# A change to a kernel

A Trainium2 kernel in raw Bass. Each change is traced through the code before it is run; then its result is given, and at the end why.

## The inputs

The reference program's inputs, by name, type and shape:

~~~text
L0_attn_x: float32 [4, 512, 128]
L0_attn_Wq: float32 [128, 128]
L0_attn_Wk: float32 [8, 128]
L0_attn_Wv: float32 [8, 128]
L0_attn_Wf: float32 [128, 128]
L0_attn_bf: float32 [128]
L0_ffn_gate_kernel: float32 [128, 16]
L0_ffn_gate_bias: float32 [16]
L0_ffn_w_gate: float32 [16, 128, 64]
L0_ffn_w_up: float32 [16, 128, 64]
L0_ffn_w_down: float32 [16, 64, 128]
L0_ffn_sw_gate: float32 [128, 128]
L0_ffn_sw_up: float32 [128, 128]
L0_ffn_sw_down: float32 [128, 128]
~~~

## The kernel

This version passes the check below. Parts that the changes do not touch are left out, as marked.

~~~python
from contextlib import ExitStack
import concourse.bass as bass
from concourse import mybir
ALU = mybir.AluOpType
ACT = mybir.ActivationFunctionType
AX = mybir.AxisListType
F32 = mybir.dt.float32
F32R = mybir.dt.float32r
P = 128
NB, SEQ, D = 4, 512, 128
NT = SEQ // P
E, M = 16, 64
CH = E * M // P + 1
NP2 = CH - 1
GROUPS, TOP_GROUPS, TOP_K, ROUTE_SCALE = 4, 2, 4, 2.5
# ... lines 16 to 22 stand in the diff
G4 = 4
NG = NB * G4
B32, B64 = SEQ // 32, SEQ // 64
W32, W64 = 96, 128
# ... lines 27 to 32 stand in the diff
PASS = NB * CH
SLOTS = PASS + DOWN_LAG
FFN1, ATTN, FFN2 = 0, 1, 2
# ... lines 36 to 65 stand in the diff
XA_STATS = {(FFN1, 22): 0, (FFN1, 30): 1, (ATTN, 1): 2, (ATTN, 5): 3}
XA_NORM = {(FFN1, 23): 0, (FFN1, 31): 1, (ATTN, 2): 2, (ATTN, 6): 3}
XA_COLUMNS = {(FFN1, 25): 0, (ATTN, 0): 1, (ATTN, 4): 2, (ATTN, 8): 3}
Q_PROJ = {(FFN1, 26): 0, (ATTN, 1): 1, (ATTN, 5): 2, (ATTN, 9): 3}
KV_PROJ = {(FFN1, 27): 0, (ATTN, 1): 1, (ATTN, 5): 2, (ATTN, 9): 3}
# ... lines 71 to 77 stand in the diff
    return max(0, DEEP - 1 - DOWN_LAG + (n + 1) // 2 - n)
def chunks(kind, s, lag):
    if kind == ATTN:
        return []
    first = PASS if kind == FFN2 else 0
    def slot(n):
        return n - first + lag + (extra(n) if lag and kind == FFN1 else 0)
# ... lines 85 to 91 stand in the diff
        def sb(name, shape, dt=F32):
            return ctx.enter_context(nc.sbuf_tensor(name, shape, dt))
        def ps(name, shape):
            return ctx.enter_context(nc.psum_tensor(name, shape, F32))
        def sem(name):
            return ctx.enter_context(nc.semaphore(name))
        X = sb("X", [P, NB, NT, D])
        wg_hi, wg_lo = sb("wg_hi", [P, CH * P], F32R), sb("wg_lo", [P, CH * P], F32R)
        wu_hi, wu_lo = sb("wu_hi", [P, CH * P], F32R), sb("wu_lo", [P, CH * P], F32R)
        wd_sb = sb("wd_sb", [P, CH * D])
        gk_raw = sb("gk_raw", [P, E])
        gk_parts = sb("gk_parts", [P, 2, E], F32R)
# ... lines 104 to 112 stand in the diff
        zeros = sb("zeros", [2 * PARTS, 2 * PAD])
        stats, mv = sb("stats", [P, NT, 6]), sb("mv", [P, NT, 2])
        var_eps, rstd, shift = sb("var_eps", [P, NT]), sb("rstd", [P, NT]), sb("shift", [P, NT])
        xn = sb("xn", [P, NT, D])
        xt_hi, xt_lo = sb("xt_hi", [P, 2, SEQ], F32R), sb("xt_lo", [P, 2, SEQ], F32R)
        r_exp, r_logit_lo, r_logit = sb("r_exp", [P, NT, E]), sb("r_logit_lo", [P, NT, E]), sb("r_logit", [P, NT, E])
        r_den, r_score, r_choice = sb("r_den", [P, NT, E]), sb("r_score", [P, NT, E]), sb("r_choice", [P, NT, E])
# ... lines 120 to 129 left out
        comb = sb("comb", [P, NT, 32])
        comb_t = sb("comb_t", [E, SEQ])
# ... lines 132 to 141 left out
        v_one = sb("v_one", [P, 2, B64, 32])
# ... lines 143 to 149 left out
        max_t = sb("max_t", [P, 2, 32])
        probs = sb("probs", [P, 2, 4, SEQ])
# ... lines 152 to 158 stand in the diff
        def ring_at(n):
            return raw[:, (n - RING) * SEQ:(n - RING + 1) * SEQ] if RING <= n < DEEP else ring[:, n % RING]
        pG, pU = ps("pG", [P, 2, SEQ]), ps("pU", [P, 2, SEQ])
        pY = ps("pY", [P, 2, SEQ])
        p0, p1 = ps("p0", [P, SEQ]), ps("p1", [P, SEQ])
        comb_dram = nc.dram_tensor("comb_dram", (2, E, SEQ), F32, kind="Internal").ap()
        q_dram = nc.dram_tensor("q_dram", (2, NH, PARTS, SEQ), F32, kind="Internal").ap()
# ... lines 166 to 170 left out
        x_in = [sem(f"x_in{b}") for b in range(NB)]
        wg_in, wu_in, wd_in = ([sem(f"{w}_in{i}") for i in range(3)] for w in ("wg", "wu", "wd"))
        ident_in_done, gk_in, route_in, attn_w_in, out_done = (
            sem(n) for n in ("ident_in_done", "gk_in", "route_in", "attn_w_in", "out_done"))
        rows_moved, rows_in, pads_in = sem("rows_moved"), sem("rows_in"), sem("pads_in")
        zeroed, diag_zeroed, pads_zeroed, v_zeroed, warm = (
            sem(n) for n in ("zeroed", "diag_zeroed", "pads_zeroed", "v_zeroed", "warm"))
# ... lines 178 to 184 stand in the diff
        logits_psum, logits_lo_done, logits_done = sem("logits_psum"), sem("logits_lo_done"), sem("logits_done")
        gate_exp_done, route_step = sem("gate_exp_done"), sem("route_step")
        comb_psum, comb_t_done, comb_stored = sem("comb_psum"), sem("comb_t_done"), sem("comb_stored")
        c_in = [sem(f"c_in{e}") for e in range(CRING)]
        g_psum, u_psum, silu_done, gu_done = sem("g_psum"), sem("u_psum"), sem("silu_done"), sem("gu_done")
        hid_done, down_done = sem("hid_done"), sem("down_done")
        y_copied, y_back, x_added = sem("y_copied"), sem("y_back"), sem("x_added")
        astats_done, amv_done, aeps_done, arstd_done, acentred_done, axn_done = (
            sem(n) for n in ("astats_done", "amv_done", "aeps_done", "arstd_done", "acentred_done", "axn_done"))
        xa_psum, xa_hi_done, xa_lo_done = sem("xa_psum"), sem("xa_hi_done"), sem("xa_lo_done")
        q_psum, q_hi_done, q_lo_done = sem("q_psum"), sem("q_hi_done"), sem("q_lo_done")
        kv_psum, k_hi_done, k_lo_done, v_cols_done, v_psum, v_done = (
            sem(n) for n in ("kv_psum", "k_hi_done", "k_lo_done", "v_cols_done", "v_psum", "v_done"))
        q_stored, k_stored = sem("q_stored"), sem("k_stored")
        q_stage_in, q_rep_done = sem("q_stage_in"), sem("q_rep_done")
        k_diag_in = [sem(f"k_diag_in{i}") for i in range(2)]
        q_t_in = [sem(f"q_t_in{i}") for i in range(2)]
        m_in = [sem(f"m_in{i}") for i in range(2)]
        k_t_in = [sem(f"k_t_in{i}") for i in range(G4)]
        s_psum, max_done, m_hi_done, m_lo_done, m_t_done = (
            sem(n) for n in ("s_psum", "max_done", "m_hi_done", "m_lo_done", "m_t_done"))
        st_psum, exp_done, pv_psum, o_copied, back_psum = (
            sem(n) for n in ("st_psum", "exp_done", "pv_psum", "o_copied", "back_psum"))
        o_inv_done, o_norm_done, ot_psum, ot_copied, attn_psum, attn_added = (
            sem(n) for n in ("o_inv_done", "o_norm_done", "ot_psum", "ot_copied", "attn_psum", "attn_added"))
        def wait(eng, s, n):
            if n > 0:
                eng.wait_ge(s, n)
# ... lines 213 to 216 left out
        def _(sp):
            x_t = x.rearrange("(u t p) d -> u p t d", p=P, t=NT)
            out_t = out.rearrange("(u t p) d -> u p t d", p=P, t=NT)
            sp.dma_start(X[:, 0], x_t[0]).then_inc(x_in[0], 16)
            sp.dma_start(gk_raw[:], gk).then_inc(gk_in, 16)
            sp.dma_start(ident[:], ident_in).then_inc(ident_in_done, 16)
            for i in range(3):
                sp.dma_start(third(wg_raw, i), third(wg, i)).then_inc(wg_in[i], 16)
                sp.dma_start(third(wu_raw, i), third(wu, i)).then_inc(wu_in[i], 16)
            sp.dma_start(gbias_sb[:], gbias).then_inc(route_in, 16)
            sp.dma_start(tri[:], tri_in).then_inc(route_in, 16)
            sp.dma_start(X[:, 1], x_t[1]).then_inc(x_in[1], 16)
            for i in range(3):
                sp.dma_start(third(wd_sb, i), third(wd, i)).then_inc(wd_in[i], 16)
            for b in (2, 3):
                sp.dma_start(X[:, b], x_t[b]).then_inc(x_in[b], 16)
            def combine_weights(r):
                sp.wait_ge(comb_t_done, r + 1)
                sp.dma_start(comb_dram[r % 2], comb_t[:]).then_inc(comb_stored, 16)
                sp.wait_ge(comb_stored, 16 * (r + 1))
                for e in range(NP2):
                    if r > 0:
                        sp.wait_ge(hid_done, hids(CH * (r - 1) + e))
                    sp.dma_start(c_all[:, e], comb_dram[r % 2, 2 * e:2 * e + 2].unsqueeze(0)
                                 .to_broadcast([M, 2, SEQ])).then_inc(c_in[e], 16)
            def store_q(a):
# ... lines 243 to 247 left out
                sp.dma_start(dst[:, 0:HD], q_hi[:].bitcast(F32)).then_inc(q_stored, 16)
                sp.dma_start(dst[:, HD:2 * HD], q_hi[:].bitcast(F32)).then_inc(q_stored, 16)
                sp.wait_ge(q_lo_done, a + 1)
                sp.dma_start(dst[:, 2 * HD:3 * HD], q_lo[:].bitcast(F32)).then_inc(q_stored, 16)
            def store_k(a):
                dst = k_dram[a % 2, :, PAD:PAD + SEQ]
                if a >= 2:
                    sp.wait_ge(k_t_in[G4 - 1], 16 * (a - 1))
                sp.wait_ge(k_hi_done, a + 1)
                sp.dma_start(dst[0:HD], k_hi[:].bitcast(F32)).then_inc(k_stored, 16)
                sp.dma_start(dst[2 * HD:3 * HD], k_hi[:].bitcast(F32)).then_inc(k_stored, 16)
                sp.wait_ge(k_lo_done, a + 1)
                sp.dma_start(dst[HD:2 * HD], k_lo[:].bitcast(F32)).then_inc(k_stored, 16)
            def load_k_diag(a, h):
                sp.wait_ge(k_stored, 48 * (a + 1))
                if a > 0:
                    sp.wait_ge(s_psum, 2 * (G4 * (a - 1) + 2 * h + 2))
# ... lines 265 to 268 left out
            def load_q_stage(a):
                sp.wait_ge(q_stored, 48 * (a + 1))
                wait(sp, q_rep_done, 2 * a)
                rows = q_dram[a % 2].rearrange("(c j) r t -> j r c t", j=4)
                for j in range(4):
                    sp.dma_start(q_stage[PARTS * j:PARTS * (j + 1)].bitcast(F32), rows[j]).then_inc(q_stage_in, 16)
# ... lines 275 to 281 left out
            def load_k_t(a, g):
                sp.wait_ge(k_stored, 48 * (a + 1))
                if a > 0:
                    sp.wait_ge(st_psum, 4 * (G4 * (a - 1) + g + 1))
                sp.dma_start(k_t[0:PARTS, 2 * g:2 * g + 2].bitcast(F32),
                             windows(k_dram[a % 2], P * g, 2, 64, W64)).then_inc(k_t_in[g], 16)
            def store_out(b):
                sp.wait_ge(x_added, NB + b + 1)
                sp.dma_start(out_t[b], X[:, b]).then_inc(out_done, 16)
# ... lines 291 to 298 stand in the diff
            sp.dma_start(mask32_dram, mask32_in).then_inc(rows_moved, 16)
            sp.wait_ge(rows_moved, 4 * 16)
            sp.wait_ge(pads_zeroed, 1)
            k_all = k_dram.rearrange("u r t -> (u r) t")
            sp.dma_start(windows(k_all, 0, 2, PAD + SEQ, PAD), zeros[:].rearrange("p (s k) -> p s k", s=2))\
                .then_inc(pads_in, 16)
            for kind, lo, hi in ((0, 0, 1), (1, 1, B64 - 1), (2, B64 - 1, B64)):
                sp.dma_start(k_t[PARTS:KQ, lo:hi].bitcast(F32),
                             krows_dram[:, kind:kind + 1].to_broadcast([KQ - PARTS, hi - lo, W64])).then_inc(rows_in, 16)
            for h in range(2):
                sp.dma_start(q_t[PARTS:KQ - 2, h].bitcast(F32).rearrange("p n (b q) -> p (n b) q", q=64),
                             qrows_dram.unsqueeze(1).to_broadcast([KQ - 2 - PARTS, 2 * NH, 64])).then_inc(rows_in, 16)
            sp.wait_ge(diag_zeroed, 1)
            sp.dma_start(q_rep[4 * PARTS:P].bitcast(F32).rearrange("p h b c q -> p (h b c) q"),
                         eye32_dram.unsqueeze(1).to_broadcast([32, 4 * B32, 32])).then_inc(rows_in, 16)
            for h in range(2):
                rows = k_diag[4 * PARTS:P, h].bitcast(F32).rearrange("p b j k -> p (b j) k")
# ... lines 316 to 365 left out
            for h in range(2):
                sp.wait_ge(x_added, UNITS + h)
                tiles = slice(h * NT // 2, (h + 1) * NT // 2)
                sp.dma_start(out_t[NB - 1][:, tiles], X[:, NB - 1, tiles]).then_inc(out_done, 16)
            sp.wait_ge(out_done, 16 * (NB + 1))
        @block.gpsimd
        def _(pool):
            pool.memset(half[:], -0.5).then_inc(zeroed, 1)
            pool.memset(r_masked[:], PICKED).then_inc(zeroed, 1)
            pool.memset(comb[:], 0.0).then_inc(zeroed, 1)
            def rstd_of(r):
                pool.wait_ge(eps_done, r + 1)
                wait(pool, xn_done, NT * r)
                pool.tensor_tensor(rstd[:], var_eps[:], half[:], ALU.pow).then_inc(rstd_done, 1)
            def normalize_attention(a):
                pool.wait_ge(aeps_done, a + 1)
                pool.tensor_tensor(arstd[:], avar_eps[:], half[:], ALU.pow).then_inc(arstd_done, 1)
                wait(pool, xa_psum, a)
                pool.tensor_tensor(axn[:], X[:, a], amv[:, :, 0:1].to_broadcast([P, NT, D]), ALU.subtract)\
                    .then_inc(acentred_done, 1)
                pool.wait_ge(acentred_done, a + 1)
                pool.tensor_tensor(axn[:], axn[:], arstd[:].unsqueeze(2).to_broadcast([P, NT, D]), ALU.mult)\
                    .then_inc(axn_done, 1)
            def hid(n):
                pool.wait_ge(gu_done, n + 1)
# ... lines 391 to 396 stand in the diff
                for part in range(2):
                    pool.dma_start(q_t[KQ - 2 + part:KQ - 1 + part, n % 2].bitcast(F32)
                                   .rearrange("p h t -> p (h t)").rearrange("p (r q) -> p r q", q=32),
                                   max_t[part:P:2, n % 2]).then_inc(m_in[n % 2], 16)
            def spread_q(a, h):
                pool.wait_ge(q_stage_in, 64 * (a + 1))
                if a > 0:
                    pool.wait_ge(s_psum, 2 * (G4 * (a - 1) + 2 * h + 2))
# ... lines 405 to 409 left out
            pool.memset(zeros[:], 0.0).then_inc(pads_zeroed, 1)
            pool.memset(k_diag[:].bitcast(F32), 0.0).then_inc(diag_zeroed, 1)
            pool.memset(v_one[:], 0.0).then_inc(zeroed, 1)
            pool.wait_ge(zeroed, 4)
            pool.memset(v_one[:, :, :, HD:HD + 1], 1.0).then_inc(zeroed, 1)
            for slot in TIMELINE:
                kind, t = slot
                if slot in X_STATS:
                    rstd_of(X_STATS[slot])
# ... lines 419 to 428 stand in the diff
        def _(act):
            def normalize(r):
                act.wait_ge(shift_done, r + 1)
                wait(act, xt_psum, r)
                for t in range(NT if r > 0 else NT // 2):
                    act.activation(xn[:, t], X[:, r % NB, t], ACT.Identity, bias=shift[:, t:t + 1],
                                   scale=rstd[:, t:t + 1]).then_inc(xn_done, 1)
            def columns_hi(r):
                act.wait_ge(xt_psum, r + 1)
                wait(act, u_psum, CH * (r - 1))
                act.activation(xt_hi[:, r % 2], p0[:], ACT.Copy).then_inc(xt_hi_done, 1)
            def logits_lo(r):
                act.wait_ge(logits_psum, r + 1)
                act.activation(r_logit_lo[:], p0[:, 0:NT * 2 * E].rearrange("p (t h e) -> p t h e", t=NT, h=2)
                               [:, :, 1, :], ACT.Copy).then_inc(logits_lo_done, 1)
            def gate_exp(r):
                act.wait_ge(logits_done, r + 1)
                act.activation(r_exp[:], r_logit[:], ACT.Exp, scale=-1.0).then_inc(gate_exp_done, 1)
# ... lines 447 to 453 stand in the diff
                    act.wait_ge(w_lo_dve, 6)
                elif n >= DEEP:
                    act.wait_ge(down_done, n - (DEEP if n < DEEP + RING else RING) + 1)
                act.activation(ring_at(n), pG[:, n % 2], ACT.Silu).then_inc(silu_done, 1)
            def copy_y(u):
                act.wait_ge(down_done, CH * (u + 1))
# ... lines 460 to 470 stand in the diff
                act.wait_ge(xa_psum, a + 1)
                wait(act, kv_psum, a)
                act.activation(xa_hi[:], p0[:], ACT.Copy).then_inc(xa_hi_done, 1)
            def q_high(a):
                act.wait_ge(q_psum, a + 1)
                wait(act, q_stored, 48 * a)
                act.activation(q_hi[:], p0[:], ACT.Copy).then_inc(q_hi_done, 1)
            def kv_high(a):
                act.wait_ge(kv_psum, a + 1)
                wait(act, k_stored, 48 * a)
                act.activation(k_hi[:], p0[0:HD, :], ACT.Copy).then_inc(k_hi_done, 1)
                wait(act, v_psum, a)
                act.activation(v_cols[32:64, PAD:PAD + SEQ], p0[32:64, :], ACT.Copy).then_inc(v_cols_done, 1)
            def exps(n, i):
                act.wait_ge(st_psum, 4 * n + i + 1)
                wait(act, pv_psum, n - 1)
                if n == 0 and i == 0:
                    act.wait_ge(down_done, DEEP)
                act.activation(probs[:, n % 2, i], pU[:, i % 2], ACT.Exp).then_inc(exp_done, 1)
            def copy_o(n):
                act.wait_ge(pv_psum, n + 1)
# ... lines 492 to 502 stand in the diff
                act.wait_ge(wg_in[i], 16)
                act.activation(third(wg_hi, i), third(wg_raw, i), ACT.Copy).then_inc(w_hi_done, 1)
                act.wait_ge(wu_in[i], 16)
                act.activation(third(wu_hi, i), third(wu_raw, i), ACT.Copy).then_inc(w_hi_done, 1)
# ... lines 507 to 514 left out
            for slot in TIMELINE:
# ... lines 516 to 526 left out
                if slot in X_COLUMNS:
                    columns_hi(X_COLUMNS[slot])
                if slot in LOGITS:
                    logits_lo(LOGITS[slot])
                    gate_exp(LOGITS[slot])
                if kind == ATTN and 0 <= t - 2 < NG:
                    exps(t - 2, 0)
# ... lines 534 to 544 stand in the diff
                    kv_high(KV_PROJ[slot])
                if slot in COMB:
                    combine_columns(COMB[slot])
            for h in range(2):
                cols = slice(h * SEQ // 2, (h + 1) * SEQ // 2)
                act.wait_ge(down_done, CH * UNITS)
                act.wait_ge(y_back, UNITS - 1)
                act.activation(y_sb[:, cols], pY[:, (UNITS - 1) % 2, cols], ACT.Copy).then_inc(y_copied, 1)
        @block.vector
        def _(dve):
            def layernorm(r):
# ... lines 556 to 562 stand in the diff
                wait(dve, shift_done, r)
                for t in range(NT):
                    dve.bn_aggr(mv[:, t], stats[:, t]).then_inc(mv_done, 1)
                dve.wait_ge(mv_done, NT * (r + 1))
                wait(dve, rstd_done, r)
                dve.tensor_scalar(var_eps[:], mv[:, :, 1], EPS, None, ALU.add).then_inc(eps_done, 1)
# ... lines 569 to 572 left out
            def attention_layernorm(a):
                dve.wait_ge(x_added, a + 1)
                for t in range(NT):
                    dve.bn_stats(astats[:, t], X[:, a, t]).then_inc(astats_done, 1)
                dve.wait_ge(astats_done, NT * (a + 1))
                wait(dve, axn_done, a)
                for t in range(NT):
                    dve.bn_aggr(amv[:, t], astats[:, t]).then_inc(amv_done, 1)
                dve.wait_ge(amv_done, NT * (a + 1))
                dve.tensor_scalar(avar_eps[:], amv[:, :, 1], EPS, None, ALU.add).then_inc(aeps_done, 1)
# ... lines 583 to 586 left out
            def sum_logits(r):
                dve.wait_ge(logits_lo_done, r + 1)
                dve.tensor_tensor(r_logit[:], p0[:, 0:NT * 2 * E].rearrange("p (t h e) -> p t h e", t=NT, h=2)
                                  [:, :, 0, :], r_logit_lo[:], ALU.add).then_inc(logits_done, 1)
            def route(run, k):
# ... lines 592 to 648 left out
                elif k == 21:
                    wait(dve, comb_psum, run)
# ... lines 651 to 657 left out
            def add_ffn(u):
                dve.wait_ge(y_back, u + 1)
                slab = X[:, u % NB].rearrange("p t d -> p (t d)")
                dve.scalar_tensor_tensor(slab, p1[:], 0.5, slab, ALU.mult, ALU.add).then_inc(x_added, 1)
            def attention_weights_lo():
                dve.wait_ge(attn_hi_done, 1)
# ... lines 664 to 672 stand in the diff
            def q_low(a):
                dve.wait_ge(q_hi_done, a + 1)
                dve.tensor_tensor(q_lo[:], p0[:], q_hi[:].bitcast(F32), ALU.subtract).then_inc(q_lo_done, 1)
            def k_low(a):
                dve.wait_ge(v_cols_done, a + 1)
                dve.tensor_tensor(k_lo[:], p0[0:HD, :], k_hi[:].bitcast(F32), ALU.subtract).then_inc(k_lo_done, 1)
            def v_rows(a):
                dve.wait_ge(v_psum, a + 1)
                wait(dve, pv_psum, G4 * (a - 1))
                dve.tensor_copy(v_one[:, a % 2, :, 0:HD], p0[:, 0:B64 * 32].rearrange("p (i d) -> p i d", d=32)
                                [:, :, 0:HD]).then_inc(v_done, 1)
            def negated_max(n, h):
                dve.wait_ge(s_psum, 2 * n + h + 1)
                wait(dve, m_lo_done, n)
# ... lines 687 to 689 left out
            def max_columns(n):
                dve.wait_ge(max_done, 2 * n + 2)
                wait(dve, m_t_done, n)
# ... lines 693 to 697 left out
                wait(dve, m_in[n % 2], 32 * (n // 2))
                dve.transpose(max_t[:, n % 2], max_parts[:].rearrange("p j b h -> p (j b h)")).then_inc(m_t_done, 1)
            def output_rows(n):
                back = pY[:, 1].rearrange("p (s r) -> p s r", r=32)
                dve.wait_ge(back_psum, n + 1)
                dve.reciprocal(o_inv[:], back[:, :, HD]).then_inc(o_inv_done, 1)
                dve.wait_ge(o_inv_done, n + 1)
# ... lines 705 to 714 stand in the diff
            layernorm(0)
            def weights_lo(i):
                dve.wait_ge(w_hi_done, 2 * i + 1)
                dve.tensor_tensor(third(wg_lo, i), third(wg_raw, i), third(wg_hi, i).bitcast(F32), ALU.subtract)\
                    .then_inc(w_lo_dve, 1)
                dve.wait_ge(w_hi_done, 2 * i + 2)
                dve.tensor_tensor(third(wu_lo, i), third(wu_raw, i), third(wu_hi, i).bitcast(F32), ALU.subtract)\
# ... lines 722 to 733 left out
            sum_logits(0)
            dve.wait_ge(zeroed, 3)
# ... lines 736 to 742 stand in the diff
                for n in chunks(kind, t, 0):
# ... lines 744 to 750 stand in the diff
                if slot in X_COLUMNS:
                    columns_lo(X_COLUMNS[slot])
                if slot in LOGITS:
# ... lines 754 to 760 stand in the diff
                if slot in XA_COLUMNS:
                    attention_columns_lo(XA_COLUMNS[slot])
                if slot in Q_PROJ:
                    q_low(Q_PROJ[slot])
                if kind == ATTN and 0 <= t - 4 < NG:
                    output_rows(t - 4)
                if kind == ATTN and t < NG:
                    negated_max(t, 1)
                    max_columns(t)
                if slot in KV_PROJ:
                    k_low(KV_PROJ[slot])
                if slot == (FFN1, 29):
# ... lines 773 to 780 stand in the diff
                dve.scalar_tensor_tensor(tiles, (p0, p1)[h][:, 0:SEQ // 2], 0.5, tiles, ALU.mult, ALU.add)\
                    .then_inc(x_added, 1)
        @block.tensor
        def _(pe):
            def three(dst, w_hi, w_lo, x_hi, x_lo):
                pe.matmul(dst, w_hi, x_hi, start=True, stop=False)
                pe.matmul(dst, w_lo, x_hi, start=False, stop=False)
                return pe.matmul(dst, w_hi, x_lo, start=False, stop=True)
# ... lines 789 to 797 stand in the diff
                    ins = pe.transpose(p0[:, P * t:P * (t + 1)], xn[:, t], ident[:])
                ins.then_inc(xt_psum, 1)
            def logits(r):
                pe.wait_ge(xt_hi_done, r + 1)
                pe.wait_ge(xt_lo_done, r + 1)
                for t in range(NT):
                    tok = slice(P * t, P * (t + 1))
                    dst = p0[:, 2 * E * t:2 * E * (t + 1)]
# ... lines 806 to 809 left out
            def combine_to_columns(r):
                pe.wait_ge(route_step, ROUTE_STEPS * (r + 1))
# ... lines 812 to 824 stand in the diff
                if e == 0:
                    pe.wait_ge(xt_hi_done, u + 1)
# ... lines 827 to 829 left out
                if n == PASS:
                    pe.wait_ge(max_done, 2 * NG)
                wait(pe, silu_done, n - 1)
# ... lines 833 to 835 left out
            def up(n):
# ... lines 837 to 839 left out
                if n == PASS:
                    pe.wait_ge(exp_done, 4 * NG)
                wait(pe, gu_done, n - 1)
# ... lines 843 to 845 left out
            def down(n):
# ... lines 847 to 849 left out
                if e == 0:
                    wait(pe, y_copied, u - 1)
                    if u == 4:
                        pe.wait_ge(o_copied, NG)
                    if u == 5:
                        pe.wait_ge(o_norm_done, NG)
# ... lines 856 to 861 left out
            def y_to_rows(u):
                pe.wait_ge(y_copied, u + 1)
                if u == 0:
                    pe.wait_ge(comb_t_done, 3)
                elif u in (1, 3):
                    pe.wait_ge(x_added, u)
                else:
                    pe.wait_ge(comb_t_done, u + 2)
                for t in range(NT):
                    cols = slice(P * t, P * (t + 1))
                    ins = pe.transpose(p1[:, cols], y_sb[:, cols], ident[:])
                ins.then_inc(y_back, 1)
            def attention_to_columns(a):
# ... lines 875 to 884 stand in the diff
            def q_proj(a):
                if a == 0:
# ... lines 887 to 889 left out
                three(p0[:], wq_hi[:], wq_lo[:], xa_hi[:], xa_lo[:]).then_inc(q_psum, 1)
            def kv_proj(a):
                pe.wait_ge(q_lo_done, a + 1)
                three(p0[:], wkv_hi[:], wkv_lo[:], xa_hi[:], xa_lo[:]).then_inc(kv_psum, 1)
# ... lines 894 to 902 left out
            def scores(n, h):
                a, g = divmod(n, G4)
                wait(pe, max_done, 2 * n + h)
# ... lines 906 to 917 left out
            def key_scores(n, i):
                a, g = divmod(n, G4)
                b, heads = divmod(i, 2)
# ... lines 921 to 924 left out
                if n == 0 and i == 0:
                    pe.wait_ge(gu_done, PASS)
# ... lines 927 to 946 stand in the diff
                if n == 0:
                    pe.wait_ge(y_copied, 4)
                for c in range(4):
                    ins = pe.transpose(pY[:, 1, P * c:P * (c + 1)], o_raw[:, P * c:P * (c + 1)], ident[:])
                ins.then_inc(back_psum, 1)
            def output_to_columns(n):
# ... lines 953 to 984 stand in the diff
            pe.wait_ge(ident_in_done, 16)
# ... lines 986 to 988 left out
            for slot in TIMELINE:
# ... lines 990 to 1001 left out
                if slot in COMB and kind != ATTN:
                    combine_to_columns(COMB[slot])
# ... lines 1004 to 1008 left out
                    down(n)
                if kind == ATTN and 0 <= t - 2 < NG:
                    key_scores(t - 2, 0)
# ... lines 1012 to 1034 stand in the diff
                pe.wait_ge(y_copied, UNITS + h)
                for t in range(NT // 2):
                    cols = slice(h * SEQ // 2 + P * t, h * SEQ // 2 + P * (t + 1))
                    ins = pe.transpose((p0, p1)[h][:, P * t:P * (t + 1)], y_sb[:, cols], ident[:])
                ins.then_inc(y_back, 1)
def kernel(**inputs):
# ... lines 1041 to 1043 left out
    def a(name):
        return np.asarray(inputs[name])
    def put(z):
        return np.ascontiguousarray(z)
    wg = np.concatenate([a("L0_ffn_w_gate").reshape(NP2, 2, D, M).transpose(2, 0, 3, 1).reshape(D, E * M),
                         a("L0_ffn_sw_gate")], 1)
    wu = np.concatenate([a("L0_ffn_w_up").reshape(NP2, 2, D, M).transpose(2, 0, 3, 1).reshape(D, E * M),
                         a("L0_ffn_sw_up")], 1)
    wd = np.concatenate([a("L0_ffn_w_down").reshape(NP2, 2, M, D).transpose(0, 2, 1, 3).reshape(NP2, P, D),
                         a("L0_ffn_sw_down")[None]], 0).transpose(1, 0, 2)
# ... lines 1054 to 1061 stand in the diff
        ok = (np.abs(q - k) <= WINDOW) & (k >= first_key) & (k < limit)
        return np.where(ok, 0.0, MASKED).astype(np.float32)
    mask32 = np.stack([band(32, W32, 0, W32), band(32, W32, -W32, W32), band(32, W32, -W32, 32)], 1)
    krows = np.zeros((KQ - PARTS, 3, W64), np.float32)
    krows[HD:HD + 64] = np.stack([band(64, W64, 0, W64), band(64, W64, -W64, W64), band(64, W64, -W64, 64)], 1)
# ... lines 1067 to 1080 stand in the diff
    nc = bacc.Bacc("TRN2", target_bir_lowering=False, num_devices=1)
    args = [nc.dram_tensor(n, z.shape, mybir.dt.from_np(z.dtype), kind="ExternalInput").ap()
            for n, z in arrays.items()]
    out = nc.dram_tensor("out", (NB * SEQ, D), F32, kind="ExternalOutput").ap()
    macaron(nc, *args, out)
    r = run_bass_kernel_spmd(nc, [arrays], core_ids=[0])
    return r.results[0]["out"].reshape(NB, SEQ, D)
~~~

## The check

Each version is built for the chip and then run in the instruction-level simulator with its race detector on. The run must end, and the outputs must be finite and agree with the reference within bounds. A version can fail by a data race, a semaphore race, a deadlock, NaN or inf, wrong values, a read of memory that it has not written, or a refusal by the build. The simulator fills memory that was never written with NaN and refuses most reads of bytes that still belong to an earlier tile.

## Change 1, to the kernel above

~~~diff
--- before.py
+++ after.py
@@ -16,7 +16,6 @@
 HD, WINDOW = 8, 32
 NH = D // HD
 EPS = 1e-5
-BR = P // 2 + 1
 UNITS = 2 * NB
 PICKED = -1e30
 MASKED = -2.0 ** 100
@@ -27,6 +26,7 @@
 PAD = 32
 KROW = SEQ + 2 * PAD
 PARTS = 3 * HD
+NQ = 4
 KQ = 98
 HID_LAG, DOWN_LAG = 3, 5
 RING, DEEP, CRING = 8, 16, 8
@@ -36,30 +36,31 @@
 def timeline():
     order = [(FFN1, s) for s in range(PASS)]
     late = [(FFN1, s) for s in range(PASS, SLOTS)]
-    for t in range(NG + 3):
+    for t in range(NG + 2):
         order.append((ATTN, t))
         order += late[2 * t:2 * t + 2]
-    order += [(FFN2, 0), (ATTN, NG + 3)]
-    order += [(FFN2, s) for s in range(1, SLOTS)]
+    for t in range(3):
+        order += [(FFN2, t), (ATTN, NG + 2 + t)]
+    order += [(FFN2, s) for s in range(3, SLOTS)]
     return order
 TIMELINE = timeline()
 X_STATS = {(FFN1, 3): 1, (FFN1, 12): 2, (FFN1, 16): 3, (ATTN, 9): 4, (ATTN, 14): 5, (FFN2, 7): 6, (FFN2, 16): 7}
 X_SHIFT = {(FFN1, 4): 1, (FFN1, 13): 2, (FFN1, 17): 3, (ATTN, 10): 4, (ATTN, 15): 5, (FFN2, 8): 6, (FFN2, 17): 7}
-X_NORM = {(FFN1, 5): 1, (FFN1, 14): 2, (FFN1, 18): 3, (ATTN, 11): 4, (ATTN, 16): 5, (FFN2, 9): 6, (FFN2, 18): 7}
-X_COLUMNS = {(FFN1, 6): 1, (FFN1, 15): 2, (FFN1, 19): 3, (ATTN, 12): 4, (FFN2, 1): 5, (FFN2, 10): 6, (FFN2, 19): 7}
-LOGITS = {(FFN1, 7): 1, (FFN1, 16): 2, (FFN1, 20): 3, (ATTN, 13): 4, (FFN2, 2): 5, (FFN2, 11): 6, (FFN2, 20): 7}
+X_NORM = {(FFN1, 5): 1, (FFN1, 14): 2, (FFN1, 18): 3, (ATTN, 10): 4, (ATTN, 16): 5, (FFN2, 9): 6, (FFN2, 18): 7}
+X_COLUMNS = {(FFN1, 6): 1, (FFN1, 15): 2, (FFN1, 19): 3, (ATTN, 11): 4, (FFN2, 1): 5, (FFN2, 10): 6, (FFN2, 19): 7}
+LOGITS = {(FFN1, 7): 1, (FFN1, 16): 2, (FFN1, 20): 3, (ATTN, 12): 4, (FFN2, 2): 5, (FFN2, 11): 6, (FFN2, 20): 7}
 ROUTE_STEPS = 21
 ROUTE = {(FFN1, 0): (0, 0, 3), (FFN1, 1): (0, 3, 6), (FFN1, 2): (0, 6, 9), (FFN1, 4): (0, 9, 12),
          (FFN1, 5): (0, 12, 14), (FFN1, 6): (0, 14, 17), (FFN1, 7): (0, 17, 19), (FFN1, 8): (0, 19, 21),
          (FFN1, 9): (1, 0, 3), (FFN1, 10): (1, 3, 6), (FFN1, 11): (1, 6, 9), (FFN1, 13): (1, 9, 14),
          (FFN1, 14): (1, 14, 18), (FFN1, 15): (1, 18, 21),
          (FFN1, 17): (2, 0, 7), (FFN1, 18): (2, 7, 14), (FFN1, 19): (2, 14, 21),
-         (ATTN, 14): (4, 0, 7), (ATTN, 15): (4, 7, 14), (ATTN, 16): (4, 14, 21)}
+         (ATTN, 13): (4, 0, 7), (ATTN, 14): (4, 7, 14), (ATTN, 15): (4, 14, 21)}
 for _kind, _first, _runs in ((FFN1, 21, (3,)), (FFN2, 3, (5, 6, 7))):
     for _j, _r in enumerate(_runs):
         for _i, (_a, _b) in enumerate(((0, 4), (4, 8), (8, 12), (12, 16), (16, 21))):
             ROUTE[(_kind, _first + CH * _j + _i)] = (_r, _a, _b)
-COMB = {(FFN1, 8): 0, (FFN1, 16): 1, (FFN1, 20): 2, (FFN1, 26): 3, (ATTN, 17): 4, (FFN2, 8): 5, (FFN2, 17): 6,
+COMB = {(FFN1, 8): 0, (FFN1, 16): 1, (FFN1, 20): 2, (FFN1, 26): 3, (ATTN, 16): 4, (FFN2, 8): 5, (FFN2, 17): 6,
         (FFN2, 26): 7}
 Y_COPY = {(FFN1, 20): 0, (FFN1, 24): 1, (FFN1, 33): 2, (ATTN, 3): 3, (FFN2, 15): 4, (FFN2, 24): 5, (FFN2, 33): 6}
 Y_ROWS = {(FFN1, 21): 0, (FFN1, 25): 1, (FFN1, 34): 2, (ATTN, 3): 3, (FFN2, 16): 4, (FFN2, 25): 5, (FFN2, 34): 6}
@@ -71,7 +72,7 @@
 V_ROWS = {(FFN1, 29): 0, (ATTN, 2): 1, (ATTN, 6): 2, (ATTN, 10): 3}
 Q_SPREAD = {(FFN1, 34): (0, 0), (FFN1, 35): (0, 1), (ATTN, 3): (1, 0), (ATTN, 4): (1, 1), (ATTN, 7): (2, 0),
             (ATTN, 8): (2, 1), (ATTN, 11): (3, 0), (ATTN, 12): (3, 1)}
-PROJECT = {(ATTN, 7): 0, (ATTN, 11): 1, (ATTN, 15): 2, (ATTN, 19): 3}
+BIAS = {(FFN1, 33): 0, (ATTN, 1): 1, (ATTN, 5): 2, (ATTN, 9): 3}
 def hids(n):
     return sum(1 for m in range(n + 1) if m % CH < NP2)
 def extra(n):
@@ -85,7 +86,7 @@
     return [n for n in range(first, first + PASS) if slot(n) == s]
 def windows(row, start, count, step, width):
     return bass.AP(tensor=row.tensor, offset=row.offset + start, ap=[list(row.ap[0]), [step, count], [1, width]])
-def macaron(nc, x, wg, wu, wd, gk, gbias, wq, wkv, wf, bias_in, ones_in, ident_in, tri_in, mask32_in, qrows_in,
+def macaron(nc, x, wg, wu, wd, gk, gbias, wq, wkv, wf, bias_in, ident_in, tri_in, mask32_in, qrows_in,
             krows_in, out):
     ctx = ExitStack()
     with ctx:
@@ -104,9 +105,8 @@
         gbias_sb = sb("gbias_sb", [P, E])
         wq_hi, wq_lo = sb("wq_hi", [P, D], F32R), sb("wq_lo", [P, D], F32R)
         wkv_hi, wkv_lo = sb("wkv_hi", [P, P], F32R), sb("wkv_lo", [P, P], F32R)
-        wf_sb = sb("wf_sb", [P, 2, D])
-        bias_raw, bias_parts = sb("bias_raw", [BR, D]), sb("bias_parts", [BR, D], F32R)
-        ones_raw, ones_rows = sb("ones_raw", [BR, P]), sb("ones_rows", [BR, P], F32R)
+        wf_sb = sb("wf_sb", [P, D])
+        bias_sb = sb("bias_sb", [P, D])
         ident = sb("ident", [P, P])
         tri = sb("tri", [P, GROUPS, GROUPS])
         half = sb("half", [P, NT])
@@ -152,7 +152,7 @@
         o_raw = sb("o_raw", [P, SEQ])
         o_inv = sb("o_inv", [P, 16])
         o_norm = sb("o_norm", [P, 16, HD])
-        o_t = sb("o_t", [P, G4, P])
+        o_t = sb("o_t", [P, NQ, P])
         raw = probs[:].rearrange("p a b t -> p (a b t)")
         wg_raw, wu_raw = (raw[:, i * CH * P:(i + 1) * CH * P] for i in range(2))
         wq_raw, wkv_raw, wq_scaled = (o_raw[:, i * P:(i + 1) * P] for i in range(3))
@@ -178,7 +178,7 @@
         gk_hi_done, gk_lo_done = sem("gk_hi_done"), sem("gk_lo_done")
         w_hi_done, w_lo_dve = sem("w_hi_done"), sem("w_lo_dve")
         wq_scaled_done, attn_hi_done, attn_lo_done = sem("wq_scaled_done"), sem("attn_hi_done"), sem("attn_lo_done")
-        bias_hi_done, bias_lo_done = sem("bias_hi_done"), sem("bias_lo_done")
+        bias_added = sem("bias_added")
         stats_done, mv_done, eps_done, rstd_done, shift_done, xn_done = (
             sem(n) for n in ("stats_done", "mv_done", "eps_done", "rstd_done", "shift_done", "xn_done"))
         xt_psum, xt_hi_done, xt_lo_done = sem("xt_psum"), sem("xt_hi_done"), sem("xt_lo_done")
@@ -291,8 +291,7 @@
             sp.dma_start(wq_raw, wq).then_inc(attn_w_in, 16)
             sp.dma_start(wkv_raw, wkv).then_inc(attn_w_in, 16)
             sp.dma_start(wf_sb[:], wf).then_inc(attn_w_in, 16)
-            sp.dma_start(bias_raw[:], bias_in).then_inc(attn_w_in, 16)
-            sp.dma_start(ones_raw[:], ones_in).then_inc(attn_w_in, 16)
+            sp.dma_start(bias_sb[:], bias_in).then_inc(attn_w_in, 16)
             sp.dma_start(krows_dram, krows_in).then_inc(rows_moved, 16)
             sp.dma_start(qrows_dram, qrows_in).then_inc(rows_moved, 16)
             sp.dma_start(eye32_dram, ident_in[0:32, 0:32]).then_inc(rows_moved, 16)
@@ -391,6 +390,11 @@
                 pool.wait_ge(c_in[n % CH], 16 * (n // CH + 1))
                 pool.tensor_tensor(ring_at(n), ring_at(n), c_all[:, n % CH], ALU.mult)\
                     .then_inc(hid_done, 1)
+            def add_bias(a):
+                pool.wait_ge(axn_done, a + 1)
+                pool.wait_ge(attn_w_in, 4 * 16)
+                pool.tensor_tensor(X[:, a], X[:, a], bias_sb[:].unsqueeze(1).to_broadcast([P, NT, D]), ALU.add)\
+                    .then_inc(bias_added, 1)
             def max_rows(n):
                 pool.wait_ge(m_t_done, n + 1)
                 wait(pool, st_psum, 4 * (n - 1))
@@ -419,10 +423,12 @@
                 for n in chunks(kind, t, HID_LAG):
                     if n % CH < NP2:
                         hid(n)
+                if kind == ATTN and 1 <= t <= NG:
+                    max_rows(t - 1)
                 if slot in XA_NORM:
                     normalize_attention(XA_NORM[slot])
-                if kind == ATTN and 1 <= t <= NG:
-                    max_rows(t - 1)
+                if slot in BIAS:
+                    add_bias(BIAS[slot])
                 if slot in Q_SPREAD:
                     spread_q(*Q_SPREAD[slot])
         @block.scalar
@@ -447,7 +453,7 @@
             def combine_columns(r):
                 act.wait_ge(comb_psum, r + 1)
                 wait(act, comb_stored, 16 * r)
-                act.activation(comb_t[:], p1[0:E, :], ACT.Copy).then_inc(comb_t_done, 1)
+                act.activation(comb_t[:], (p0 if r == NB else p1)[0:E, :], ACT.Copy).then_inc(comb_t_done, 1)
             def silu(n):
                 act.wait_ge(g_psum, n + 1)
                 if n == RING:
@@ -460,11 +466,9 @@
                 wait(act, y_back, u)
                 act.activation(y_sb[:], pY[:, u % 2], ACT.Copy).then_inc(y_copied, 1)
             def attention_weights():
-                act.wait_ge(attn_w_in, 5 * 16)
+                act.wait_ge(attn_w_in, 4 * 16)
                 act.mul(wq_scaled, wq_raw, float(HD) ** -0.5).then_inc(wq_scaled_done, 1)
                 act.activation(wkv_hi[:], wkv_raw, ACT.Copy).then_inc(attn_hi_done, 1)
-                act.activation(bias_parts[:], bias_raw[:], ACT.Copy).then_inc(bias_hi_done, 1)
-                act.activation(ones_rows[:], ones_raw[:], ACT.Copy).then_inc(bias_hi_done, 1)
                 act.wait_ge(wq_scaled_done, 1)
                 act.activation(wq_hi[:], wq_scaled, ACT.Copy).then_inc(attn_hi_done, 1)
             def attention_columns(a):
@@ -492,11 +496,12 @@
                 if n == 0:
                     act.wait_ge(attn_lo_done, 2)
                 wait(act, back_psum, n)
-                act.activation(o_raw[:], pY[:, 0], ACT.Copy).then_inc(o_copied, 1)
+                act.activation(o_raw[:].rearrange("p (h b q) -> p b h q", b=2, q=64),
+                               pY[:, 0].rearrange("p (b h q) -> p b h q", b=2, q=64), ACT.Copy).then_inc(o_copied, 1)
             def output_columns(n):
                 act.wait_ge(ot_psum, n + 1)
-                wait(act, attn_psum, n // G4)
-                act.activation(o_t[:, n % G4], p1[:, 0:P], ACT.Copy).then_inc(ot_copied, 1)
+                wait(act, attn_psum, n - NQ + 1)
+                act.activation(o_t[:, n % NQ], p1[:, P * (n % 2):P * (n % 2 + 1)], ACT.Copy).then_inc(ot_copied, 1)
             act.wait_ge(gk_in, 16)
             act.activation(gk_parts[:, 0], gk_raw[:], ACT.Copy).then_inc(gk_hi_done, 1)
             def weights_hi(i):
@@ -534,11 +539,11 @@
                     exps(t - 2, 1)
                 if slot in Q_PROJ:
                     q_high(Q_PROJ[slot])
-                if kind == ATTN and 0 <= t - 3 < NG:
-                    copy_o(t - 3)
                 if kind == ATTN and 0 <= t - 2 < NG:
                     exps(t - 2, 2)
                     exps(t - 2, 3)
+                if kind == ATTN and 0 <= t - 3 < NG:
+                    copy_o(t - 3)
                 if kind == ATTN and 0 <= t - 4 < NG:
                     output_columns(t - 4)
                 if slot in KV_PROJ:
@@ -556,7 +561,7 @@
                 if r < NB:
                     dve.wait_ge(x_in[r], 16)
                 else:
-                    dve.wait_ge(attn_added, r - NB + 1)
+                    dve.wait_ge(attn_added, G4 * (r - NB + 1))
                 for t in range(NT):
                     dve.bn_stats(stats[:, t], X[:, r % NB, t]).then_inc(stats_done, 1)
                 dve.wait_ge(stats_done, NT * (r + 1))
@@ -664,9 +669,6 @@
                 dve.tensor_tensor(wkv_lo[:], wkv_raw, wkv_hi[:].bitcast(F32), ALU.subtract).then_inc(attn_lo_done, 1)
                 dve.wait_ge(attn_hi_done, 2)
                 dve.tensor_tensor(wq_lo[:], wq_scaled, wq_hi[:].bitcast(F32), ALU.subtract).then_inc(attn_lo_done, 1)
-                dve.wait_ge(bias_hi_done, 1)
-                dve.tensor_tensor(bias_parts[BR - 1:BR, :], bias_raw[BR - 1:BR, :],
-                                  bias_parts[BR - 1:BR, :].bitcast(F32), ALU.subtract).then_inc(bias_lo_done, 1)
             def attention_columns_lo(a):
                 dve.wait_ge(xa_hi_done, a + 1)
                 dve.tensor_tensor(xa_lo[:], p0[:], xa_hi[:].bitcast(F32), ALU.subtract).then_inc(xa_lo_done, 1)
@@ -705,10 +707,12 @@
                 wait(dve, ot_psum, n)
                 dve.tensor_tensor(o_norm[:], back[:, :, 0:HD], o_inv[:].unsqueeze(2).to_broadcast([P, 16, HD]),
                                   ALU.mult).then_inc(o_norm_done, 1)
-            def add_attention(a):
-                slab = X[:, a].rearrange("p t d -> p (t d)")
-                dve.wait_ge(attn_psum, a + 1)
-                dve.tensor_tensor(slab, p0[:], slab, ALU.add).then_inc(attn_added, 1)
+            def add_attention(n):
+                a, g = divmod(n, G4)
+                dve.wait_ge(attn_psum, n + 1)
+                dve.wait_ge(bias_added, a + 1)
+                dve.tensor_tensor(X[:, a, g], p1[:, P * (2 + n % 2):P * (3 + n % 2)], X[:, a, g], ALU.add)\
+                    .then_inc(attn_added, 1)
             dve.memset(ring[:, 0], 0.0).then_inc(warm, 1)
             dve.memset(v_cols[32:64, 0:PAD], 0.0).then_inc(v_zeroed, 1)
             dve.memset(v_cols[32:64, PAD + SEQ:KROW], 0.0).then_inc(v_zeroed, 1)
@@ -736,7 +740,7 @@
             dve.wait_ge(route_in, 32)
             for slot in TIMELINE:
                 kind, t = slot
-                if slot in ROUTE:
+                if slot in ROUTE and kind != ATTN:
                     r, lo, hi = ROUTE[slot]
                     for k in range(lo + 1, hi + 1):
                         route(r, k)
@@ -744,7 +748,7 @@
                     gu(n)
                 if kind == ATTN and t < NG:
                     negated_max(t, 0)
-                if slot in X_STATS:
+                if slot in X_STATS and kind != ATTN:
                     layernorm(X_STATS[slot])
                 if slot in X_SHIFT:
                     shift_of(X_SHIFT[slot])
@@ -754,7 +758,7 @@
                     sum_logits(LOGITS[slot])
                 if slot == (FFN1, 18):
                     attention_weights_lo()
-                if slot in XA_STATS:
+                if slot in XA_STATS and kind != ATTN:
                     attention_layernorm(XA_STATS[slot])
                 if slot in Y_ROWS:
                     add_ffn(Y_ROWS[slot])
@@ -773,8 +777,17 @@
                     dve.wait_ge(zeroed, 5)
                 if slot in V_ROWS:
                     v_rows(V_ROWS[slot])
-                if slot in PROJECT:
-                    add_attention(PROJECT[slot])
+                if kind == ATTN and 0 <= t - 5 < NG:
+                    add_attention(t - 5)
+                if kind == ATTN:
+                    if slot in X_STATS:
+                        layernorm(X_STATS[slot])
+                    if slot in XA_STATS:
+                        attention_layernorm(XA_STATS[slot])
+                    if slot in ROUTE:
+                        r, lo, hi = ROUTE[slot]
+                        for k in range(lo + 1, hi + 1):
+                            route(r, k)
             for h in range(2):
                 tiles = X[:, NB - 1, h * NT // 2:(h + 1) * NT // 2].rearrange("p t d -> p (t d)")
                 dve.wait_ge(y_back, UNITS + h)
@@ -789,9 +802,9 @@
             def columns(r):
                 pe.wait_ge(xn_done, NT * (r + 1))
                 if r == 4:
-                    pe.wait_ge(attn_added, 2)
+                    pe.wait_ge(v_done, NB)
                 elif r == 5:
-                    pe.wait_ge(attn_added, 4)
+                    pe.wait_ge(comb_t_done, 5)
                 else:
                     wait(pe, logits_done, r)
                 for t in range(NT):
@@ -812,13 +825,13 @@
                 if r in (1, 2):
                     pe.wait_ge(comb_t_done, r)
                 elif r == 4:
-                    pe.wait_ge(ot_copied, 14)
+                    pe.wait_ge(logits_done, 5)
                 elif r == 5:
-                    pe.wait_ge(ot_copied, NG)
+                    pe.wait_ge(attn_added, NG)
                 else:
                     wait(pe, x_added, r - 1)
                 for t in range(NT):
-                    ins = pe.transpose(p1[0:32, P * t:P * (t + 1)], comb[:, t], ident[:])
+                    ins = pe.transpose((p0 if r == NB else p1)[0:32, P * t:P * (t + 1)], comb[:, t], ident[:])
                 ins.then_inc(comb_psum, 1)
             def gate(n):
                 u, e = divmod(n, CH)
@@ -875,10 +888,8 @@
                 pe.wait_ge(axn_done, a + 1)
                 if a == 0:
                     pe.wait_ge(logits_done, NB)
-                elif a < 3:
+                else:
                     pe.wait_ge(v_done, a)
-                else:
-                    pe.wait_ge(attn_added, 1)
                 for t in range(NT):
                     ins = pe.transpose(p0[:, P * t:P * (t + 1)], axn[:, t], ident[:])
                 ins.then_inc(xa_psum, 1)
@@ -927,20 +938,21 @@
                 wait(pe, exp_done, 4 * n + i - 1)
                 pe.matmul(pU[:, i % 2], k_t[:, 2 * g + b], q_t[:, n % 2, 8 * heads:8 * heads + 8, 64 * b:64 * (b + 1)],
                           start=True, stop=True).then_inc(st_psum, 1)
-            def weighted_values(n):
+            def weighted_values(n, b):
                 a, g = divmod(n, G4)
-                pe.wait_ge(exp_done, 4 * n + 4)
-                wait(pe, o_copied, n)
-                if n == 0:
-                    pe.wait_ge(y_copied, 3)
-                if g == 0:
-                    pe.wait_ge(v_done, a + 1)
-                for b in range(2):
-                    for j in range(4):
-                        ins = pe.matmul(pY[32 * j:32 * j + 32, 0, 256 * b:256 * (b + 1)], v_one[:, a % 2, 2 * g + b],
-                                        probs[:, n % 2, 2 * b + j // 2, 256 * (j % 2):256 * (j % 2 + 1)],
-                                        start=True, stop=True)
-                ins.then_inc(pv_psum, 1)
+                if b == 0:
+                    pe.wait_ge(exp_done, 4 * n + 4)
+                    wait(pe, o_copied, n)
+                    if n == 0:
+                        pe.wait_ge(y_copied, 3)
+                    if g == 0:
+                        pe.wait_ge(v_done, a + 1)
+                for j in range(4):
+                    ins = pe.matmul(pY[32 * j:32 * j + 32, 0, 256 * b:256 * (b + 1)], v_one[:, a % 2, 2 * g + b],
+                                    probs[:, n % 2, 2 * b + j // 2, 256 * (j % 2):256 * (j % 2 + 1)],
+                                    start=True, stop=True)
+                if b == 1:
+                    ins.then_inc(pv_psum, 1)
             def output_to_rows(n):
                 pe.wait_ge(o_copied, n + 1)
                 wait(pe, o_norm_done, n)
@@ -953,32 +965,14 @@
                 pe.wait_ge(o_norm_done, n + 1)
                 if n == 0:
                     pe.wait_ge(x_added, 4)
-                elif n == 14:
-                    pe.wait_ge(comb_t_done, 5)
-                else:
-                    pe.wait_ge(ot_copied, n)
-                pe.transpose(p1[:, 0:P], o_norm[:].rearrange("p s d -> p (s d)"), ident[:]).then_inc(ot_psum, 1)
-            def project(a):
-                pe.wait_ge(ot_copied, G4 * (a + 1))
-                if a == 0:
-                    pe.wait_ge(v_done, 3)
-                    pe.wait_ge(bias_hi_done, 2)
-                    pe.wait_ge(bias_lo_done, 1)
-                elif a == 1:
-                    pe.wait_ge(v_done, 4)
-                elif a == 2:
-                    pe.wait_ge(logits_done, 5)
-                else:
-                    pe.wait_ge(attn_added, 3)
-                pe.matmul(p0[:].rearrange("p (t d) -> p t d", d=D), ones_rows[:],
-                          bias_parts[:].unsqueeze(1).to_broadcast([BR, NT, D]), start=True, stop=False)
-                for g in range(G4):
-                    for i in range(2):
-                        for b in range(2):
-                            rows = slice(64 * b, 64 * (b + 1))
-                            ins = pe.matmul(p0[rows, P * g:P * (g + 1)], o_t[rows, g, 64 * i:64 * (i + 1)],
-                                            wf_sb[rows, i], start=False, stop=g == G4 - 1 and i == 1)
-                ins.then_inc(attn_psum, 1)
+                wait(pe, ot_copied, n - 1)
+                pe.transpose(p1[:, P * (n % 2):P * (n % 2 + 1)], o_norm[:].rearrange("p s d -> p (s d)"), ident[:])\
+                    .then_inc(ot_psum, 1)
+            def project(n):
+                pe.wait_ge(ot_copied, n + 1)
+                wait(pe, attn_added, n - 1)
+                pe.matmul(p1[:, P * (2 + n % 2):P * (3 + n % 2)], o_t[:, n % NQ], wf_sb[:], start=True, stop=True)\
+                    .then_inc(attn_psum, 1)
             pe.wait_ge(warm, 1)
             for _ in range(4):
                 pe.matmul(pY[:, 1], ring[:, 0, 0:P], ring[:, 0], start=True, stop=True)
@@ -1012,23 +1006,25 @@
                     key_scores(t - 2, 1)
                 if kind == ATTN and 0 <= t - 4 < NG:
                     output_to_rows(t - 4)
+                if kind == ATTN and 0 <= t - 3 < NG:
+                    weighted_values(t - 3, 0)
                 if kind == ATTN and t < NG:
                     scores(t, 1)
                 if kind == ATTN and 0 <= t - 3 < NG:
-                    weighted_values(t - 3)
+                    weighted_values(t - 3, 1)
                 if kind == ATTN and 0 <= t - 2 < NG:
                     key_scores(t - 2, 2)
                     key_scores(t - 2, 3)
                 if slot in KV_PROJ:
                     kv_proj(KV_PROJ[slot])
+                if kind == ATTN and 0 <= t - 5 < NG:
+                    project(t - 5)
                 if kind == ATTN and 0 <= t - 4 < NG:
                     output_to_columns(t - 4)
                 if slot in COMB and kind == ATTN:
                     combine_to_columns(COMB[slot])
                 if slot in V_ROWS:
                     v_to_rows(V_ROWS[slot])
-                if slot in PROJECT:
-                    project(PROJECT[slot])
             pe.wait_ge(logits_done, UNITS)
             pe.wait_ge(x_added, UNITS - 1)
             for h in range(2):
@@ -1054,8 +1050,7 @@
     wkv = np.zeros((D, P), np.float32)
     wkv[:, 0:HD] = a("L0_attn_Wk").T
     wkv[:, 32:32 + HD] = a("L0_attn_Wv").T
-    wf = a("L0_attn_Wf").T.reshape(4, 2, 2, HD, D).transpose(1, 0, 3, 2, 4).reshape(P // 2, 2, D)
-    wf = np.concatenate([wf, wf], 0)
+    wf = a("L0_attn_Wf").T.reshape(4, 4, HD, D).transpose(1, 0, 2, 3).reshape(D, D)
     def band(queries, width, first_key, limit):
         q = np.arange(queries)[:, None]
         k = np.arange(width)[None, :] - WINDOW
@@ -1067,14 +1062,12 @@
     krows[HD + 64:] = 1.0
     qrows = np.zeros((KQ - 2 - PARTS, 64), np.float32)
     qrows[HD:] = np.eye(64)
-    ones = np.zeros((BR, P), np.float32)
-    ones[[0, BR - 1]] = 1.0
     tri = np.broadcast_to(np.tril(np.ones((GROUPS, GROUPS), np.float32), -1), (P, GROUPS, GROUPS))
     arrays = {
         "x": put(a("L0_attn_x").reshape(NB * SEQ, D)), "wg": put(wg), "wu": put(wu), "wd": put(wd.reshape(P, CH * D)),
         "gk": put(a("L0_ffn_gate_kernel")), "gbias": put(np.broadcast_to(a("L0_ffn_gate_bias"), (P, E))),
         "wq": put(a("L0_attn_Wq").T), "wkv": wkv, "wf": put(wf),
-        "bias_in": put(np.broadcast_to(a("L0_attn_bf"), (BR, D))), "ones_in": ones,
+        "bias_in": put(np.broadcast_to(a("L0_attn_bf"), (P, D))),
         "ident_in": np.eye(P, dtype=np.float32), "tri_in": put(tri), "mask32_in": put(mask32), "qrows_in": qrows,
         "krows_in": krows,
     }
~~~

### Trace

1. Diff in order.
- Constants: BR goes, NQ = 4 arrives. Timeline: ATTN 0..17, then FFN2 0, ATTN 18, FFN2 1, ATTN 19, FFN2 2, ATTN 20. Tables for r = 4 move one slot earlier; BIAS replaces PROJECT.
- SBUF: `wf_sb` becomes [P, D], `bias_sb` is new, the ones rows and bias parts go, and `o_t` has NQ slots. `attn_w_in` counts four DMAs.
- Pool: `add_bias`; `max_rows` moves ahead of the attention norm.
- ACT: `combine_columns` reads p0 for r = 4, `copy_o` permutes columns and comes later, `output_columns` reads p1 quarters 0 and 1.
- DVE: `add_attention(n)` reads p1 quarters 2 and 3 per group; stats and routing in ATTN move to the slot end.
- PE: new p0 waits, split `weighted_values`, two-slot `output_to_columns`, per-group `project`.
- Host: new `wf` order, full-height bias.

2. Trips. `project(t - 5)` runs for t = 5..20, so n = 0..15. The timeline reaches ATTN 20. `attn_psum` and `attn_added` both end at 16, and `pe.wait_ge(attn_added, NG)` before combine 5 can be met.

3. Do head order and weights still agree? Head 4j + h lies in pY rows 32j.., column 256b + 64h + q. `copy_o` puts it at 128h + 64b + q. Transpose c = h then gives partition 64b + q, column 128h + 32j + d, so s = 4h + j. The host's `reshape(4, 4, HD, D).transpose(1, 0, 2, 3)` gives rows in order (h, j, d). They match, and group g is the 128 tokens of `X[:, a, g]`.

4. Bias. The four remaining DMAs give 64, which is what `pool.wait_ge(attn_w_in, 4 * 16)` asks. `add_bias(a)` waits `axn_done` a + 1, so attention's readers of X[:, a] are finished. `dve.wait_ge(bias_added, a + 1)` orders the later add. For n = 12, DVE slot 17 needs the bias of slot 9. The norm of a = 3 is at slot 6, so no cycle follows.

5. Removed p0 waits. With `project` gone from p0, attention columns a = 3 at ATTN 8 need only v_rows(2): `pe.wait_ge(v_done, a)`. Columns(4) at ATTN 11 wait `v_done` 4, filled at ATTN 10. Combine 4 at ATTN 16 waits `logits_done` 5, and columns(5) wait `comb_t_done` 5. Every p0 owner is thus handed over whole. The old waits on the bias parts vanish with their buffers.

6. Earlier r = 4 work. Layernorm 4 at the end of DVE slot 9 waits `attn_added` 4, met by add(3) in slot 8. Pool in slot 9 begins with `rstd_of(4)` and holds max_rows(8) until DVE's slot end. DVE slot 9 needs `m_in[1]` at 32 * 4, supplied by max_rows(1, 3, 5, 7), the last in slot 8. Project(4) needs ot_copied 5, supplied by ACT slot 8. No loop closes here. Shift and norm follow in slot 10, and routing 4 runs in slots 13 to 15, before combine 4 in slot 16.

7. `o_t` reuse: output_columns(4) rewrites slot 0 after `wait(act, attn_psum, n - NQ + 1)`, that is attn_psum 1, so project(0) has read it. The value waits `wait(pe, o_copied, n)` and `exp_done` 4n + 4 stay before the b = 0 half. The increment is on the last b = 1 matmul, after which PE writes have completed in program order, so `copy_o` sees both halves.

8. p1 bytes. p1 is [P, 512] fp32, 2048 bytes per partition: one bank. Quarters 0 and 1 hold transposed outputs, 2 and 3 hold projections. Does a quarter get overwritten early? Transpose n follows ot_copied n - 1, freeing quarter n % 2. Project n follows attn_added n - 1, freeing quarter 2 + n % 2. Byte ranges are safe.

9. Are engines kept apart in that bank? First ACT against PE. In slot t = n + 4 PE issues project(n - 1) before transpose n, and project(n - 1) has `pe.wait_ge(ot_copied, n + 1)` with its own index n - 1, so ot_copied n. ACT's copy of n - 1 is finished before transpose n begins. The looser wait in output_to_columns does not expose this pair.

10. Next DVE against PE. Take slot 9: project(4) writes columns 256..383 and raises `attn_psum` to 5. DVE's add(4) may then read p1. PE's next listed p1 writer is transpose 5 into columns 128..255, under `o_norm_done` 6 and `ot_copied` 4. DVE raised o_norm_done 6 in `output_rows(5)`, which precedes add(4) in its own slot. Nothing makes PE wait for attn_added 5. PE's write and DVE's read can be active together in all four quadrants of p1.

11. Could a later wait order them? Transpose 5 comes before PE's next wait on `attn_added`; project(5) in slot 10 asks only attn_added 4, so even project(5) is not ordered after add(4). In the other direction, add(4) waits attn_psum 5, not ot_psum 6. Only for the first transpose is there no earlier add; for n = 1..15 the pair is open. Project(0) with transpose 1 in slot 5 is the first such pair: DVE reads columns 256..383 while PE may write 128..255.

12. A second pair is ACT's output_columns(n) against DVE's add(n - 1): both read p1, one after ot_psum n + 1, the other after attn_psum n, with no wait between. The Trainium skill's PSUM page says that two engines on one bank and quadrant collide even at disjoint columns, reads against reads included. The former flow held p1 for one engine at a time in these phases, and the final output halves use p0 and p1 separately.

13. Weighing. Layout, counts, p0 hand-over and bias order close. The remaining fault is the within-bank double buffer in p1, met first around ATTN 5, when project(0) is read by DVE and transpose 1 is free to write. Disjoint columns leave the numbers right if only byte overlap is examined, so a pass remains possible. The forecast is a PSUM bank conflict reported as a data race.

Verdict before the run: it fails with a data race (chance of passing: 37 in 100).

### Result

The version failed with a data race.

~~~text
PsumBankConflict: PSUM bank conflict (core 0): DVE READ(p1) and the earlier Activation READ(p1) both use PSUM bank 7, partitions 0-31, and nothing orders them: the earlier instruction is Activation instruction #119 and engine DVE is only synchronized with Activation instructions through #115.
Prior Instruction I-1080 : ACT Activation wait:S[ot_psum]>=3 out=[dt.float32@o_t_set+256:[[512, 128], [1, 128]]] in=[dt.float32@p1_set:[[512, 128], [1, 128]], 0, 1, 0] func=ActivationFunctionType.Copy  update:S[ot_copied]++1
Current Instruction I-2090 : DVE TensorTensor wait:S[bias_added]>=1 out=[dt.float32@X_set+128:[[2048, 128], [1, 128]]] in=[dt.float32@p1_set+384:[[512, 128], [1, 128]], dt.float32@X_set+128:[[2048, 128], [1, 128]]] op=AluOpType.add  update:S[attn_added]++1
~~~

## Trying a fix

Step 12 found it: ACT's `ot_psum>=3` copy is output_columns(2), quarter 0; DVE's p1+384 and X+128 belong to add_attention(1). The split p1 schedule leaves them unordered. Transpose n must await add n - 1, with adds moved ahead of `k_low` and `v_rows` to avoid a wait cycle.

~~~diff
--- before.py
+++ after.py
@@ -772,4 +772,6 @@
                     negated_max(t, 1)
                     max_columns(t)
+                if kind == ATTN and 0 <= t - 5 < NG:
+                    add_attention(t - 5)
                 if slot in KV_PROJ:
                     k_low(KV_PROJ[slot])
@@ -778,6 +780,4 @@
                 if slot in V_ROWS:
                     v_rows(V_ROWS[slot])
-                if kind == ATTN and 0 <= t - 5 < NG:
-                    add_attention(t - 5)
                 if kind == ATTN:
                     if slot in X_STATS:
@@ -966,5 +966,5 @@
                 if n == 0:
                     pe.wait_ge(x_added, 4)
-                wait(pe, ot_copied, n - 1)
+                wait(pe, attn_added, n)
                 pe.transpose(p1[:, P * (n % 2):P * (n % 2 + 1)], o_norm[:].rearrange("p s d -> p (s d)"), ident[:])\
                     .then_inc(ot_psum, 1)
~~~

The bank now passes through transpose n, ACT copy n, project n, DVE add n, then transpose n + 1, so all three engine pairs are ordered. The new risk is a deadlock: with the adds left late, `k_low` in slot 5 and `v_rows` in slot 6 would close cycles. After `max_columns` the add needs only earlier PE work. Left-out waits and a second hidden fault remain possible, but the printed dependencies favour a pass. Chance of passing: 84 in 100.

The patched version passed the check.

The run confirms the `p1` hand-over and the moved adds together, neither alone; it was not on a chip. The patch cures the fault. It gives up the overlap within `p1`, though the four quarters stay, and it leaves `wait(pe, attn_added, n - 1)` in `project` redundant. The forecast's "needs only earlier PE work" is false: the add also waits `bias_added`, raised by Pool, and its `project` waits ACT's `ot_copied`.

## Why change 1 failed

The deciding rule is the check's, and the Trainium skill's PSUM page agrees: ScalarE and VectorE reads overlapping in one bank and quadrant raise an error and mostly return wrong data. Before the change the add read `p0` and the copy `p1`, which are different banks, so those two reads needed no order between them. A chip is exposed; not run.

The trace in hindsight. Step 12 decided it. Its "with no wait between" fails for n = 1 and n = 5, where `kv_high` and `k_low` order copy before add.

Step 10's "PE's write and DVE's read can be active together" is false for slot 9: `k_low(3)` precedes add(4) and follows `output_columns(5)`, so transpose 5 is done.

Step 11's "for n = 1..15 the pair is open" is false: n = 1, 2, 5, 6 are closed by `k_low` or `v_rows`. Its "even project(5) is not ordered after add(4)" is false: `scores(10, 1)` waits `max_done` 21, raised after add(4).

Step 13's "met first around ATTN 5" should be ATTN 6. Step 1's "Tables for r = 4 move one slot earlier" is too wide: `X_STATS` and `X_SHIFT` stay at slots 9 and 10. The PE-DVE pair looks open at slot 7; the patched version closes it with `wait(pe, attn_added, n)`.

To carry over. When a change double-buffers column ranges inside one PSUM bank, check that each pair of engines touching the same 32-partition quadrant of it is ordered, by a wait or by a chain of waits, reads against reads included. Follow each engine's other waits slot by slot before naming the first open pair.
